# A change to a kernel

A Trainium2 kernel in raw Bass. Each change is traced through the code before it is run; then its result is given, and at the end why.

## The inputs

From the reference program:

~~~python
kernel_name = 'mk_sandwich_d2_jaxref_r8_80c9d9'
~~~

The reference program's inputs, by name, type and shape:

~~~text
L0_attn_x: float32 [4, 1024, 128]
L0_attn_w_q: float32 [128, 1024]
L0_attn_w_k: float32 [128, 1024]
L0_attn_w_v: float32 [128, 1024]
L0_attn_w_u: float32 [1024, 128]
L0_attn_b_u: float32 [128]
L0_ffn_gate_w: float32 [128, 8]
L0_ffn_gate_b: float32 [8]
L0_ffn_rw1: float32 [8, 128, 256]
L0_ffn_rb1: float32 [8, 256]
L0_ffn_rw2: float32 [8, 128, 256]
L0_ffn_rb2: float32 [8, 256]
L0_ffn_rw3: float32 [8, 256, 128]
L0_ffn_rb3: float32 [8, 128]
L0_ffn_sw1: float32 [2, 128, 256]
L0_ffn_sb1: float32 [2, 256]
L0_ffn_sw2: float32 [2, 128, 256]
L0_ffn_sb2: float32 [2, 256]
L0_ffn_sw3: float32 [2, 256, 128]
L0_ffn_sb3: float32 [2, 128]
L1_attn_norm1_w: float32 [128]
L1_attn_norm2_w: float32 [128]
L1_attn_g_wq: float32 [128, 128]
L1_attn_g_kv_down: float32 [128, 32]
L1_attn_g_k_up: float32 [32, 32]
L1_attn_g_v_up: float32 [32, 32]
L1_attn_g_wo: float32 [128, 128]
L1_attn_l_wq: float32 [128, 128]
L1_attn_l_wk: float32 [128, 32]
L1_attn_l_wv: float32 [128, 32]
L1_attn_l_wo: float32 [128, 128]
L1_ffn_norm_gamma: float32 [128]
L1_ffn_slot_norm_gamma: float32 [128]
L1_ffn_slot_embeds: float32 [8, 64, 128]
L1_ffn_w1: float32 [8, 128, 512]
L1_ffn_b1: float32 [8, 512]
L1_ffn_w2: float32 [8, 512, 128]
L1_ffn_b2: float32 [8, 128]
~~~

## The kernel

This version passes the check below. Parts that the changes do not touch are left out, as marked.

~~~python
import numpy as np
import concourse.bass as bass
from concourse import mybir
from contextlib import ExitStack
F32 = mybir.dt.float32
F32R = mybir.dt.float32r
BF16 = mybir.dt.bfloat16
U32 = mybir.dt.uint32
ALU = mybir.AluOpType
ACT = mybir.ActivationFunctionType
AX = mybir.AxisListType
ds = bass.ds
P = 128
BATCH, SEQ, D = 4, 1024, 128
NB = SEQ // P
NBLK = BATCH * NB
HALF = 512
LN_EPS = 1e-5
class Chain:
    def __init__(self, eng, sem, base=0):
        self.eng, self.sem, self.base, self.n = eng, sem, base, 0
# ... lines 22 to 26 left out
def split_passes(hi_lo_a, hi_lo_b):
    (ah, al), (bh, bl) = hi_lo_a, hi_lo_b
    return [(ah, bh), (ah, bl), (al, bh)]
NORM_STEPS = 2 * NB + 5
def layernorm_parts(dve, chain, x_of, out_of, t, count):
    def statistics(blks):
        for blk in blks:
            chain.did(dve.bn_stats(t.stats[:, blk, :], x_of(blk)))
    def variance():
# ... lines 36 to 38 left out
        chain.did(dve.tensor_tensor(t.gap[:], mean_e, mean_o, ALU.subtract))
        chain.did(dve.tensor_tensor(t.twice[:], mean_e, mean_o, ALU.add))
        chain.settle()
        chain.did(dve.scalar_tensor_tensor(t.gap[:], t.gap[:], 0.25, t.gap[:], ALU.mult, ALU.mult))
        chain.did(dve.tensor_scalar(t.mean[:], t.twice[:], 0.5, None, ALU.mult))
        chain.settle()
        dve.scalar_tensor_tensor(t.var[:], t.square[:], 1.0 / D, t.gap[:], ALU.mult, ALU.add).then_inc(t.var_ready, 1)
    def normalize(blks):
        dve.wait_ge(t.rstd_ready, count + 1)
        for blk in blks:
            chain.did(dve.tensor_scalar(out_of(blk), x_of(blk), t.mean[:, blk:blk + 1], t.rstd[:, blk:blk + 1],
                                        ALU.subtract, ALU.mult))
# ... lines 51 to 53 left out
def layernorm(*args):
    for part in layernorm_parts(*args):
        part()
# ... lines 57 to 59 left out
class NormTiles:
    def __init__(self, ctx, nc, name):
        sb = lambda n, shape: ctx.enter_context(nc.sbuf_tensor(f"{name}_{n}", shape, F32))
        sem = lambda n: ctx.enter_context(nc.semaphore(f"{name}_{n}"))
        self.stats = sb("stats", [P, NB, 6])
        self.square, self.gap, self.twice, self.mean, self.var, self.rstd = (
            sb(n, [P, NB]) for n in ("square", "gap", "twice", "mean", "var", "rstd"))
# ... lines 67 to 77 stand in the diff
    with eng.Fori(0, PAIRS // 2 - 1) as q:
        for par, pair in ((1, q * 2 + 1), (0, q * 2 + 2)):
            run(par, pair, q + 2, False, True, b, ())
    run(1, PAIRS - 1, 0, False, False, b, extra)
def attention_layer0(nc, g):
    with ExitStack() as ctx:
        def sb(name, shape, dt=F32):
            return ctx.enter_context(nc.sbuf_tensor("a_" + name, shape, dt))
        def pb(name, shape):
            return ctx.enter_context(nc.psum_tensor("a_" + name, shape, F32))
        def sem(name):
            sems.append(nc.alloc_semaphore(name="a_" + name))
            return sems[-1]
        sems = []
# ... lines 92 to 99 stand in the diff
        xT_lo = sb("xT_lo", [P, SEQ], F32R)
        q_st = [[sb(f"q_st{i}{h}", [P, SEQ], F32R) for h in range(2)] for i in range(2)]
        k_hh = [[sb(f"k_hh{i}{h}", [P, SEQ], F32R) for h in range(2)] for i in range(2)]
        k_ll = [[sb(f"k_ll{i}{h}", [P, SEQ], F32R) for h in range(2)] for i in range(2)]
        v_sb = [sb(f"v{i}", [P, NB, P]) for i in range(2)]
        probs = [sb(f"probs{i}", [P, 2, SEQ]) for i in range(2)]
        probsT = [sb(f"probsT{i}", [P, 2, SEQ]) for i in range(2)]
        outT = sb("outT", [P, PAIRS, SEQ])
        r_bc = [sb(f"r_bc{i}", [P, P]) for i in range(2)]
        neg_max, row_sum, row_inv = (sb(n, [P, NB, 2]) for n in ("neg_max", "row_sum", "row_inv"))
        norm = NormTiles(ctx, nc, "a_norm")
        scores = [pb(f"scores{h}", [P, SEQ]) for h in range(2)]
        tr = [pb(f"tr{i}", [P, HALF]) for i in range(2)]
        o_ps = pb("o_ps", [P, HALF])
        p_ps = pb("p_ps", [P, HALF])
# ... lines 115 to 120 stand in the diff
        scored, max_ready, exp_done = sem("scored"), sem("max_ready"), sem("exp_done")
        tr_done, tr_out = sem("tr_done"), [sem("tr_out_act"), sem("tr_out_dve")]
        inv_ready, inv_bc, inv_sb = sem("inv_ready"), sem("inv_bc"), sem("inv_sb")
        pv_done, out_kept = sem("pv_done"), sem("out_kept")
        y_done, y_used = sem("y_done"), sem("y_used")
        with nc.Block() as block:
            @block.sync
            def _(sp):
                def fetch(batches, signal):
                    src = g.inputs["L0_attn_x"][batches[0]:batches[-1] + 1].rearrange("b (t p) n -> p (b t) n", p=P)
                    sp.dma_start(g.x[:, batches[0] * NB:(batches[-1] + 1) * NB, :], src).then_inc(signal, 16)
# ... lines 132 to 135 left out
                sp.dma_start(w_u[:], g.inputs["L0_attn_w_u"].rearrange("(t p) n -> p t n", p=P)).then_inc(x_loaded, 16)
                sp.dma_start(b_u[:], g.inputs["L0_attn_b_u"].partition_broadcast(P)).then_inc(x_loaded, 16)
            @block.scalar
            def _(act):
                act.wait_ge(loaded, 3 * 16)
                for n in range(3):
                    act.activation(w_hl[:, 2 * n, :], raw[:, n, :], ACT.Copy).then_inc(split_hi, 1)
# ... lines 143 to 146 left out
            def _(dve):
                dve.wait_ge(first_x_loaded, 16)
                layernorm(dve, Chain(dve, norm.chain), lambda blk: g.x[:, blk, :], lambda blk: x_norm[:, blk, :], norm, 0)
                for n in range(3):
                    dve.wait_ge(split_hi, n + 1)
                    dve.tensor_tensor(w_hl[:, 2 * n + 1, :], raw[:, n, :],
                                      w_hl[:, 2 * n, :].bitcast(F32), ALU.subtract).then_inc(split_lo, 1)
                dve.wait_ge(split_lo, 3)
        CHAIN = 2 * NORM_STEPS + 1
        LAST_TURN = BANK_TURNS - 1
        with nc.Block() as block:
            @block.sync
# ... lines 159 to 178 stand in the diff
                    inverse_root(pool, norm, g.minus_half[:, 0:NB], n + 1)
            @block.tensor
# ... lines 181 to 194 stand in the diff
                    else:
# ... lines 196 to 202 stand in the diff
                    last.then_inc(proj_done, 1)
                def score(par, i, n, k, h):
                    width = (i + 1) * P
                    pe.wait_ge(exp_done, n * (2 * NB) + (2 * k - 1 + h if k else 0))
                    q = q_st[par][h][:, i * P:(i + 1) * P]
                    for c in range(0, width, HALF):
                        e = min(c + HALF, width)
                        pe.matmul(scores[h][:, c:e], q, k_hh[par][h][:, c:e], start=True, stop=False)
                        last = pe.matmul(scores[h][:, c:e], q, k_ll[par][h][:, c:e], start=False,
                                         stop=e < width)
                    last = pe.matmul(scores[h][:, i * P:width], g.ident_bf[:], g.mask_qk[:],
# ... lines 214 to 225 left out
                def spread(i, step):
                    pe.wait_ge(out_kept, step)
                    pe.wait_ge(inv_ready, step + 1)
                    for h in range(2):
                        last = pe.matmul(o_ps[h * A_HD:(h + 1) * A_HD, P:2 * P],
                                         row_inv[:, i, h:h + 1].to_broadcast([P, A_HD]), g.ident[:],
                                         start=True, stop=True)
                    last.then_inc(inv_bc, 1)
                def weigh(par, i, n, step, turns):
# ... lines 235 to 237 left out
                    for j in range(i + 1):
                        for h in range(2):
                            rows = slice(h * A_HD, (h + 1) * A_HD)
                            last = pe.matmul(o_ps[rows, 0:P], v_sb[par][:, j, rows],
                                             probsT[i % 2][:, h, j * P:(j + 1) * P], start=j == 0, stop=j == i)
                    last.then_inc(pv_done, 1)
                def attend(par, pair, loads, first, more, b, extra):
                    n = b * PAIRS + pair
                    turns = 0
# ... lines 247 to 252 stand in the diff
                        i = NB - 1 - k
                        if k:
                            turn(i + 1, n, k - 1, turns, 0)
                        score(par, i, n, k, 0)
# ... lines 257 to 262 left out
                        if k == 0:
                            projections(GROUPS_OF_STEP[k][:1])
                        score(par, i, n, k, 1)
                        if k:
                            projections(GROUPS_OF_STEP[k][:1])
                            if k == 1:
                                pe.wait_ge(proj_hi, n * GROUPS + GROUPS)
# ... lines 270 to 272 left out
                        projections(GROUPS_OF_STEP[k][1:])
# ... lines 274 to 278 left out
                    weigh(par, 0, n, n * NB + NB - 1, BANK_TURNS)
                def input_turned(b, chained):
                    pe.wait_ge(norm.chain, chained)
                    for c in range(2):
                        pe.wait_ge(tr_out[c], b * (PAIRS * BANK_TURNS))
                        for t in range(4):
                            last = pe.transpose(tr[c][:, t * P:(t + 1) * P], x_norm[:, c * 4 + t, :], g.ident[:])
                        last.then_inc(xT_done, 1)
                def output_block(blk):
                    c, t = blk // 4, blk % 4
                    for hp in range(PAIRS):
                        last = pe.matmul(scores[0][:, blk * P:(blk + 1) * P], outT[:, hp, blk * P:(blk + 1) * P],
                                         w_u[:, hp, :], start=hp == 0, stop=hp == PAIRS - 1)
                    if t == 3:
                        last.then_inc(y_done, 1)
                def input_projected(b, between):
                    between(0)
                    pe.wait_ge(xT_hi_done, b * 2 + 2)
                    pe.wait_ge(xT_lo_done, b * 2 + 2)
                    for k in range(GROUPS):
                        project(0, k, b * (PAIRS // 2) + 1, b * PAIRS)
                        between(k + 1)
                input_turned(0, NORM_STEPS)
                input_projected(0, lambda k: None)
                first_pair(attend, 0)
                with pe.Fori(0, BATCH - 1) as b:
                    other_pairs(pe, attend, b)
                    turn_last(b * PAIRS + PAIRS - 1)
                    weigh_last(1, b * PAIRS + PAIRS - 1)
                    input_turned(b + 1, b * CHAIN + 2 * NORM_STEPS)
                    pe.wait_ge(out_kept, b * (PAIRS * NB) + PAIRS * NB)
                    input_projected(b + 1, lambda k: output_block(k) if k < NB else None)
                    pe.wait_ge(y_used, b * 2 + 2)
                    first_pair(attend, b + 1)
                other_pairs(pe, attend, BATCH - 1)
                turn_last(BATCH * PAIRS - 1)
                weigh_last(1, BATCH * PAIRS - 1)
                pe.wait_ge(out_kept, BATCH * PAIRS * NB)
                for blk in range(NB):
                    output_block(blk)
            def keep_turned_groups(eng, bank, i, n, turns, h):
                m = h * ((i + 4) // 4)
                for c in range(0, i + 1, 4):
                    if m % 2 == bank:
                        width = min(4, i + 1 - c) * P
                        eng.wait_ge(tr_done, n * (2 * BANK_TURNS) + 2 * turns + m + 1)
                        out = probsT[i % 2][:, h, c * P:c * P + width]
                        if bank:
                            ins = eng.tensor_copy(out, tr[bank][:, 0:width])
                        else:
                            ins = eng.activation(out, tr[bank][:, 0:width], ACT.Copy)
                        ins.then_inc(tr_out[bank], 1)
                    m += 1
            @block.scalar
            def _(act):
# ... lines 334 to 343 stand in the diff
                                       ACT.Copy).then_inc(proj_hi, 1)
                def exponentials(i, n, k, h):
                    act.wait_ge(max_ready, n * (2 * NB) + 2 * k + h + 1)
                    width = (i + 1) * P
                    act.activation(probs[i % 2][:, h, 0:width], scores[h][:, 0:width], ACT.Exp,
                                   bias=neg_max[:, i, h:h + 1],
                                   accum_out=row_sum[:, i, h:h + 1]).then_inc(exp_done, 1)
                def attend(par, pair, loads, first, more, b, extra):
                    n = b * PAIRS + pair
# ... lines 353 to 356 left out
                    for k in range(NB):
# ... lines 358 to 362 left out
                        if k == 0:
                            if not first:
                                keep_last(n - 1)
                            projections(GROUPS_OF_STEP[k][:1])
                        exponentials(i, n, k, 0)
                        if k:
                            projections(GROUPS_OF_STEP[k][:1])
                        exponentials(i, n, k, 1)
                        projections(GROUPS_OF_STEP[k][1:])
# ... lines 372 to 374 left out
                def keep_inverse(i, step):
                    act.wait_ge(inv_bc, step + 1)
                    act.activation(r_bc[i % 2][:], o_ps[:, P:2 * P], ACT.Copy).then_inc(inv_sb, 1)
# ... lines 378 to 380 left out
                def keep_input(b):
                    for c in range(2):
                        act.wait_ge(xT_done, b * 2 + c + 1)
                        act.activation(xT_hi[:, c * HALF:(c + 1) * HALF], tr[c][:], ACT.Copy).then_inc(xT_hi_done, 1)
                    for k in range(GROUPS):
                        keep_projection(0, k, b * PAIRS)
                keep_input(0)
                first_pair(attend, 0)
                with act.Fori(0, BATCH - 1) as b:
                    other_pairs(act, attend, b)
                    keep_last(b * PAIRS + PAIRS - 1)
                    keep_input(b + 1)
                    first_pair(attend, b + 1)
                other_pairs(act, attend, BATCH - 1)
                keep_last(BATCH * PAIRS - 1)
            @block.vector
            def _(dve):
# ... lines 398 to 413 stand in the diff
                                      negate=True).then_inc(max_ready, 1)
                def attend(par, pair, loads, first, more, b, extra):
                    n = b * PAIRS + pair
                    turns = 0
# ... lines 418 to 420 left out
                    for k in range(NB):
# ... lines 422 to 428 left out
                        if k == 0:
                            if not first:
                                keep_last(n - 1)
                            projections(GROUPS_OF_STEP[k][:1])
# ... lines 433 to 436 left out
                        if k:
                            projections(GROUPS_OF_STEP[k][:1])
                        elif not first:
                            keep_output(0, pair - 1, n * NB - 1)
                        projections(GROUPS_OF_STEP[k][1:])
                        if k:
                            keep_output(i + 1, pair, n * NB + k - 1)
# ... lines 444 to 448 left out
                def keep_output(i, pair, step):
                    dve.wait_ge(pv_done, step + 1)
                    dve.tensor_tensor(outT[:, pair, i * P:(i + 1) * P], o_ps[:, 0:P], r_bc[i % 2][:],
                                      ALU.mult).then_inc(out_kept, 1)
# ... lines 453 to 455 left out
                def keep_input(b):
                    for c in range(2):
                        cols = slice(c * HALF, (c + 1) * HALF)
                        dve.wait_ge(xT_hi_done, b * 2 + c + 1)
                        dve.tensor_tensor(xT_lo[:, cols], tr[c][:], xT_hi[:, cols].bitcast(F32),
                                          ALU.subtract).then_inc(xT_lo_done, 1)
                    for k in range(GROUPS):
                        keep_low_part(0, k, b * PAIRS)
                def finish_pairs(b):
                    invert(0, b * PAIRS + PAIRS - 1, NB - 1)
                    keep_last(b * PAIRS + PAIRS - 1)
                    keep_output(0, PAIRS - 1, b * (PAIRS * NB) + PAIRS * NB - 1)
# ... lines 468 to 471 left out
                def add_bias(b):
                    for c in range(2):
                        dve.wait_ge(y_done, b * 2 + c + 1)
                        src = scores[0][:, c * HALF:(c + 1) * HALF].rearrange("p (t n) -> p t n", t=4)
                        dve.tensor_tensor(y[:, 4 * c:4 * c + 4, :], src, b_u[:].unsqueeze(1).to_broadcast([P, 4, D]),
                                          ALU.add).then_inc(y_used, 1)
                    dve.wait_ge(y_used, b * 2 + 2)
                def finish_batch(b, chain, count):
                    y_of = lambda blk: y[:, blk, :]
                    x_all = g.x[:, ds(b * NB, NB), :]
# ... lines 482 to 500 left out
                for part in finish_batch(BATCH - 1, chain, BATCH * 2 - 1):
                    part()
# ... lines 503 to 506 left out
HID = 256
HB = HID // P
CHUNKS = NBLK * P // HALF
TOP = 8
def mixture_layer0(nc, g):
    with ExitStack() as ctx:
        def sb(name, shape, dt=F32):
            return ctx.enter_context(nc.sbuf_tensor("m_" + name, shape, dt))
        def sem(name):
            return ctx.enter_context(nc.semaphore("m_" + name))
        w12 = sb("w12", [P, EXPERTS, 2, HID])
        w3 = sb("w3", [P, EXPERTS, HB, D])
        w_hl = [sb(f"w_hl{i}", [P, 2, 2, HID], F32R) for i in range(2)]
# ... lines 520 to 526 left out
        xT_hi = sb("xT_hi", [P, NBLK * P], F32R)
        xT_lo = sb("xT_lo", [P, NBLK * P], F32R)
# ... lines 529 to 541 left out
        with ExitStack() as pctx:
# ... lines 543 to 555 left out
            tr = [pctx.enter_context(nc.psum_tensor(f"m_tr{i}", [P, HALF], F32)) for i in range(2)]
            lg_ps = pctx.enter_context(nc.psum_tensor("m_lg_ps", [EXPERTS, SEQ], F32))
            lgt_ps = pctx.enter_context(nc.psum_tensor("m_lgt_ps", [P, HALF], F32))
# ... lines 559 to 561 left out
            with nc.Block() as block:
                @block.sync
                def _(sp):
# ... lines 565 to 567 left out
                    for out, src in small:
                        sp.dma_start(out, src).then_inc(small_loaded, 16)
                    with nc.allow_non_contiguous_dma(reason="biases, one value per partition"):
                        for e0, n, letter in ((0, E_ROUTED, "r"), (E_ROUTED, E_SHARED, "s")):
                            for j in range(2):
                                src = g.inputs[f"L0_ffn_{letter}b{j + 1}"].rearrange("e (h p) -> p (e h)", p=P)
                                sp.dma_start(b12[:, j, e0:e0 + n, :].rearrange("p e h -> p (e h)"),
                                             src).then_inc(loaded, 16)
# ... lines 576 to 587 left out
                def _(pe):
                    with pe.Fori(0, BATCH) as b:
# ... lines 590 to 595 left out
                        for c in range(2):
                            pe.wait_ge(xT_lo_done, b * 2 + c + 1)
                            cols = ds(b * SEQ + c * HALF, HALF)
                            todo = split_passes((gate_hl[:, 0, :], gate_hl[:, 1, :]), (xT_hi[:, cols], xT_lo[:, cols]))
                            for n, (a, r) in enumerate(todo):
                                last = pe.matmul(lg_ps[0:E_ROUTED, c * HALF:(c + 1) * HALF], a, r, start=n == 0, stop=n == 2)
# ... lines 602 to 622 left out
                def _(act):
                    act.wait_ge(small_loaded, 5 * 16)
                    act.activation(gate_hl[:, 0, :], gate_w[:], ACT.Copy).then_inc(prepared, 1)
                    with act.Fori(0, BATCH) as b:
                        for c in range(2):
                            act.wait_ge(xT_done, b * 2 + c + 1)
                            act.activation(xT_hi[:, ds(b * SEQ + c * HALF, HALF)], tr[c][:],
                                           ACT.Copy).then_inc(xT_hi_done, 1)
# ... lines 631 to 633 left out
                        act.activation(lg[:, ds(b * NB, NB), :], lgt_ps[:, 0:NB * E_ROUTED].rearrange(
                            "p (t e) -> p t e", t=NB), ACT.Copy).then_inc(lg_kept, 1)
                    act.wait_ge(gexp_ready, 1)
                    act.activation(g_exp[:], diff[:], ACT.Exp).then_inc(gexp_done, 1)
                    for b in range(BATCH):
                        act.wait_ge(gates_turned, b + 1)
                        act.activation(gatesT[b % 2][:], gt_ps[b % 2][:], ACT.Copy).then_inc(gatesT_kept, 1)
                @block.vector
                def _(dve):
                    dve.wait_ge(prepared, 2)
                    dve.tensor_tensor(gate_hl[:, 1, :], gate_w[:], gate_hl[:, 0, :].bitcast(F32),
                                      ALU.subtract).then_inc(prepared, 1)
                    with dve.Fori(0, BATCH) as b:
                        chain = Chain(dve, norm.chain, b * NORM_STEPS)
                        layernorm(dve, chain, lambda blk: g.x[:, b * NB + blk, :], lambda blk: x_norm[:, blk, :], norm, b)
                        for c in range(2):
                            cols = ds(b * SEQ + c * HALF, HALF)
                            dve.wait_ge(xT_hi_done, b * 2 + c + 1)
                            dve.tensor_tensor(xT_lo[:, cols], tr[c][:], xT_hi[:, cols].bitcast(F32),
                                              ALU.subtract).then_inc(xT_lo_done, 1)
# ... lines 654 to 659 left out
                    chain.did(dve.tensor_tensor(diff[:, :, 0:E_ROUTED], lg[:],
                                                largest.to_broadcast([P, NBLK, E_ROUTED]), ALU.subtract))
                    dve.tensor_tensor(diff[:, :, E_ROUTED:], top[:, :, 1:2], largest, ALU.subtract
# ... lines 663 to 675 left out
                    chain.did(dve.tensor_tensor(weight[:, :, 1:2], weight[:, :, 0:1], g_exp[:, :, E_ROUTED:], ALU.mult))
# ... lines 677 to 689 left out
        with ExitStack() as ectx:
# ... lines 691 to 696 left out
            part = [esb(f"part{i}", [P, 4, D]) for i in range(2)]
# ... lines 698 to 712 left out
            with nc.Block() as block:
                @block.gpsimd
                def _(pool):
                    def split_hi(par, e):
                        pool.tensor_copy(w_hl[par][:, 0], w12[:, e]).then_inc(w_hi_done, 1)
# ... lines 718 to 729 left out
                def _(pe):
                    def expert(par, q, more):
                        e = q * 2 + par
                        def chunks(t, before):
                            pe.wait_ge(w_split, e + 1)
                            def raise_(c, h):
                                cols = ds(t * (2 * HALF) + c * HALF, HALF)
                                unit = c * HB + h
                                pe.wait_ge(glu_done, before * HB + (1 if unit == 3 else 0))
                                for j in range(2):
                                    w = [w_hl[par][:, s, j, h * P:(h + 1) * P] for s in range(2)]
                                    todo = split_passes(w, (xT_hi[:, cols], xT_lo[:, cols]))
# ... lines 742 to 774 left out
                def _(dve):
                    def expert(par, q, more):
                        e = q * 2 + par
                        def chunks(t, before, ends=()):
                            def gate_up(c, h):
                                unit = c * HB + h
                                dve.wait_ge(silu_done, before * HB + unit + 1)
                                dve.scalar_tensor_tensor(glu[c][h][:], up[up_of[unit]][1][:], bias[par][:, 1, h:h + 1],
                                                         silu[unit][:],
                                                         ALU.add, ALU.mult).then_inc(glu_done, 1)
                            def weigh(c):
                                dve.wait_ge(down_done, before + c + 1)
                                dve.wait_ge(added, before)
                                dve.tensor_tensor(part[c][:], down[c][:].rearrange("p (t n) -> p t n", t=4),
                                                  gates[:, ds(t * 8 + c * 4, 4), e].unsqueeze(2).to_broadcast([P, 4, D]),
                                                  ALU.mult).then_inc(weighed, 1)
                                sums = acc[:, ds(t * 8 + c * 4, 4), :]
                                dve.wait_ge(weighed, before + c + 1)
                                dve.tensor_tensor(sums, sums, part[c][:], ALU.add).then_inc(added, 1)
# ... lines 794 to 818 left out
                    def split_lo(par, e):
                        dve.wait_ge(w_hi_done, e * 2 + 2)
                        dve.tensor_tensor(w_hl[par][:, 1], w12[:, e], w_hl[par][:, 0].bitcast(F32),
                                          ALU.subtract).then_inc(w_split, 1)
                    split_lo(0, 0)
                    experts(dve, expert)
HEADS, KV, HD = 16, 4, 8
GQ = HEADS // KV
LAT = 32
WINDOW = 32
QK = (HEADS + KV) * HD
SLOT = 32
# ... lines 831 to 834 left out
def attention_layer1(nc, g, local):
    tag = "l_" if local else "g_"
    with ExitStack() as ctx:
        def sb(name, shape, dt=F32):
            return ctx.enter_context(nc.sbuf_tensor(tag + name, shape, dt))
        def sem(name):
            return ctx.enter_context(nc.semaphore(tag + name))
# ... lines 842 to 849 left out
        qk = sb("qk", [P, NB, QK])
        squares = sb("squares", [P, NB, QK])
        part = [sb(f"part{i}", [P, NB * QK // 2]) for i in range(4)]
# ... lines 853 to 864 left out
        outT = [sb(f"outT{i}", [P, SEQ]) for i in range(2)]
# ... lines 866 to 868 left out
        s_ps = [ctx.enter_context(nc.psum_tensor(f"{tag}s_ps{i}", [P, SEQ], F32)) for i in range(2)]
        o_ps = ctx.enter_context(nc.psum_tensor(f"{tag}o_ps", [P, SEQ], F32))
        x_ps = ctx.enter_context(nc.psum_tensor(f"{tag}x_ps", [P, SEQ], F32))
# ... lines 872 to 947 left out
        with nc.Block() as block:
            @block.gpsimd
            def _(pool):
                def prepare(x):
# ... lines 952 to 956 left out
                    pool.tensor_tensor(parts[2], even, spread(sin), ALU.mult).then_inc(half_rot, 1)
                    pool.tensor_tensor(parts[3], odd, spread(cos), ALU.mult).then_inc(half_rot, 1)
# ... lines 959 to 967 left out
            def _(pe):
# ... lines 969 to 987 left out
                def project(x, c):
# ... lines 989 to 991 left out
                    for t in range(NB // 2):
                        blk = c * (NB // 2) + t
                        out = x_ps[:, t * 256:t * 256 + 192]
                        rows = slice(blk * P, (blk + 1) * P)
# ... lines 996 to 1008 left out
                def attend(b, first, last_batch):
# ... lines 1010 to 1029 left out
                    def score(n, unit):
# ... lines 1031 to 1035 left out
                        cols = query_cols(kb) if together == 1 else [(kb * P, query_cols(kb)[-1][1])]
# ... lines 1037 to 1049 left out
                    def weigh(n, chunks):
                        h, kb = n // NB, n % NB
                        cols = query_cols(kb)
# ... lines 1053 to 1112 left out
            def keep_qT_kT(eng, bank, b):
                cols = slice(bank * HALF, (bank + 1) * HALF)
# ... lines 1115 to 1117 left out
                for h in range(KV):
                    rows = slice(h * SLOT, (h + 1) * SLOT)
                    last = keep(kT[h][rows, cols], x_ps[rows, cols])
                last.then_inc(kT_kept[bank], 1)
                for j in range(GQ):
                    eng.wait_ge(qT_done, b * GQ + j + 1)
                    keep(qT[j][:, cols], (o_ps, x_ps)[j % 2][:, cols]).then_inc(qT_kept[bank], 1)
            @block.scalar
            def _(act):
                def keep_input(x):
                    act.wait_ge(normedT_done, x + 1)
                    act.activation(normedT[:], x_ps[:], ACT.Copy).then_inc(normedT_kept, 1)
                def keep_latent(x):
                    act.wait_ge(lat_done, x + 1)
                    act.activation(latT[:], x_ps[0:LAT, :], ACT.Copy).then_inc(lat_kept, 1)
                def keep_qk(x, c):
                    act.wait_ge(qkv_done, x * 2 + c + 1)
                    src = x_ps[:].rearrange("p (t n) -> p t n", t=NB // 2)
                    act.activation(qk[:, 4 * c:4 * c + 4, :], src[:, :, 0:QK], ACT.Copy).then_inc(qk_kept, 1)
                def square(x):
                    act.wait_ge(qk_kept, x * 2 + 2)
                    act.activation(squares[:], qk[:], ACT.Square).then_inc(squared, 1)
# ... lines 1140 to 1142 left out
                def high_parts(x, chained):
                    def k_part(r):
                        act.wait_ge(chain, chained)
                        act.activation(slots(k_slots)[:, :, :, r, :], k_of, ACT.Copy).then_inc(k_hi, 1)
                    def q_part(j, r):
                        act.activation(slots(q_slots[j])[:, :, :, r, :], q_of(j), ACT.Copy).then_inc(q_hi, 1)
# ... lines 1149 to 1160 left out
                def attend(b, first, last):
# ... lines 1162 to 1169 left out
                    for n in range(STEPS):
                        kb = n % NB
                        together = heads_at_once(kb)
                        for unit in range(GQ // together):
# ... lines 1174 to 1180 left out
                            src = s_ps[u % 2][:, kb * P:SEQ].unsqueeze(1)
                            if together > 1:
                                src = s_ps[u % 2][:].rearrange("p (j n) -> p j n", j=together)[:, :, 0:width]
                            act.activation(out, src, ACT.Exp, scale=float(HD) ** -0.5).then_inc(exp_done, 1)
# ... lines 1185 to 1190 left out
                    act.activation(attT[:], x_ps[:], ACT.Copy).then_inc(attT_kept, 1)
                batches(act, prepare, attend)
            @block.vector
            def _(dve):
                def normalize(x, own):
# ... lines 1196 to 1204 left out
                    dve.tensor_scalar(ss_h[:], ss_h[:], 1.0 / D, RMS_EPS, ALU.mult, ALU.add).then_inc(var_ready, 1)
                    dve.wait_ge(rs_ready, x + 1)
                    own.did(dve.tensor_tensor(normed[:], hidden, rs_h[:].unsqueeze(2).to_broadcast([P, NB, D]), ALU.mult))
                def rotate(x, own):
                    for c in range(2):
                        dve.wait_ge(qk_kept, x * 2 + c + 1)
                        src = x_ps[:].rearrange("p (t n) -> p t n", t=NB // 2)[:, :, QK:192]
                        dve.tensor_copy(v_next[:, 4 * c:4 * c + 4, :], src).then_inc(v_kept, 1)
                    own.did(dve.tensor_tensor(parts[0], even, spread(cos), ALU.mult))
                    own.did(dve.tensor_tensor(parts[1], odd, spread(sin), ALU.mult))
                def sum_rotation(x, own):
# ... lines 1216 to 1218 left out
                    dve.tensor_scalar(ssq[:], ssq[:], 1.0 / HD, RMS_EPS, ALU.mult, ALU.add).then_inc(qk_var, 1)
# ... lines 1220 to 1263 left out
                def attend(b, first, last):
# ... lines 1265 to 1272 left out
                    for h in range(KV):
                        dve.wait_ge(pv_done, b * STEPS + h * NB + NB)
                        dve.tensor_copy(outT[h % 2][:], o_ps[:]).then_inc(o_kept, 1)
# ... lines 1276 to 1279 left out
                        for j in range(GQ):
                            head = (h * GQ + j) * HD
# ... lines 1282 to 1312 left out
def soft_mixture(nc, g, out):
    with ExitStack() as ctx:
        def sb(name, shape, dt=F32):
            return ctx.enter_context(nc.sbuf_tensor("s_" + name, shape, dt))
        def sem(name):
            return ctx.enter_context(nc.semaphore("s_" + name))
# ... lines 1319 to 1334 left out
        with ExitStack() as lctx:
# ... lines 1336 to 1345 left out
            tr = [lctx.enter_context(nc.psum_tensor(f"s_tr{i}", [P, SEQ], F32)) for i in range(2)]
# ... lines 1347 to 1363 left out
            with nc.Block() as block:
# ... lines 1365 to 1451 left out
                def place(u, c):
                    src = tr[u % 2][:, c * HALF:(c + 1) * HALF].rearrange("p (t n) -> p t n", t=4)
# ... lines 1454 to 1458 left out
                def _(act):
                    def high_part(x):
                        act.wait_ge(input_turned, x + 1)
                        act.activation(xT[0][:], tr[1][:], ACT.Copy).then_inc(xT_hi_done, 1)
                    def batch(b, last):
                        def move(u):
                            to, src = place(u, 0)
                            act.wait_ge(tr_done, b * UNITS + u + 1)
                            act.activation(to(b), src, ACT.Copy).then_inc(read_act, 1)
                        for u in range(UNITS):
# ... lines 1469 to 1479 left out
                            if u - 1 == MIX_SLOTS:
                                act.wait_ge(slots_done, b + 1)
                                act.activation(slotsT[:, :, b, :], tr[0][:, 0:SLOTS].rearrange("p (e s) -> p e s", e=SE),
                                               ACT.Copy).then_inc(read_act, 1)
# ... lines 1484 to 1487 left out
                    act.activation(snT[0][:], logits[0][:, 0:SLOTS], ACT.Copy).then_inc(hi_done, 1)
                    batches(act, high_part, batch)
                @block.vector
                def _(dve):
                    def prepare_parts(x, own):
# ... lines 1493 to 1498 left out
                        def scale():
# ... lines 1500 to 1514 left out
                    def batch(b, last):
# ... lines 1516 to 1518 left out
                        def move(u):
                            to, src = place(u, 1)
                            dve.wait_ge(tr_done, b * UNITS + u + 1)
                            dve.tensor_copy(to(b), src).then_inc(read_dve, 1)
# ... lines 1523 to 1569 left out
        with ExitStack() as ectx:
# ... lines 1571 to 1650 left out
            with nc.Block() as block:
# ... lines 1652 to 1681 left out
                def _(act):
                    def take(par, b):
                        act.activation(eo_b[par][:], slot_out[:, :, b, :], ACT.Copy).then_inc(eo_ready, 1)
                    with act.Fori(0, BATCH // 2) as pair:
                        for par in range(2):
                            take(par, pair * 2 + par)
                        for par in range(2):
                            b = pair * 2 + par
                            act.wait_ge(mixT_done, b + 1)
                            act.activation(mixedT[:], flat(mixT_ps), ACT.Copy).then_inc(mixT_kept, 1)
                @block.vector
                def _(dve):
                    with dve.Fori(0, BATCH) as b:
# ... lines 1695 to 1697 left out
                        dve.tensor_tensor(mixed[:], flat(mix_ps).rearrange("p (t n) -> p t n", t=NB),
                                          inv_c[:, ds(b * NB, NB)].unsqueeze(2).to_broadcast([P, NB, D]),
                                          ALU.mult).then_inc(mix_kept, 1)
# ... lines 1701 to 1723 left out
def build(nc, aps, out, stop=9, start=0):
    g = Shared()
    g.inputs = aps
    with ExitStack() as ctx:
        def sb(name, shape, dt=F32):
            return ctx.enter_context(nc.sbuf_tensor(name, shape, dt))
# ... lines 1730 to 1740 left out
        with nc.Block() as block:
            @block.sync
            def _(sp):
                sp.dma_start(g.ident[:], g.inputs["c_ident"]).then_inc(const_loaded, 16)
                for n, (src, width) in enumerate(masks):
                    sp.dma_start(staged[n][:, 0:width], src).then_inc(const_loaded, 16)
# ... lines 1747 to 1791 left out
~~~

## The check

Each version is built for the chip and then run in the instruction-level simulator with its race detector on. The run must end, and the outputs must be finite and agree with the reference within bounds. A version can fail by a data race, a semaphore race, a deadlock, NaN or inf, wrong values, a read of memory that it has not written, or a refusal by the build. The simulator fills memory that was never written with NaN and refuses most reads of bytes that still belong to an earlier tile.

## Change 1, to the kernel above

~~~diff
--- before.py
+++ after.py
@@ -67,11 +67,11 @@
         self.var_ready, self.rstd_ready, self.chain = sem("var_ready"), sem("rstd_ready"), sem("chain")
 A_HEADS, A_HD = 16, 64
 PAIRS = A_HEADS // 2
-QK_GROUPS, V_GROUPS = 8, 2
+QK_GROUPS, V_GROUPS = 4, 2
 GROUPS = QK_GROUPS + V_GROUPS
 KEYS_SCALE = 1.0 / A_HD
 BANK_TURNS = sum((i + 4) // 4 for i in range(NB))
-GROUPS_OF_STEP = [(0,), (1, 2), (3,), (4,), (5,), (6, 7), (8,), (9,)]
+GROUPS_OF_STEP = [(k,) if k < GROUPS else () for k in range(NB)]
 def first_pair(run, b, extra=()):
     run(0, 0, 1, True, True, b, extra)
 def other_pairs(eng, run, b, extra=()):
@@ -92,8 +92,8 @@
         w_hl = sb("w_hl", [P, 6, D * 8], F32R)
         w_u = sb("w_u", [P, PAIRS, D])
         b_u = sb("b_u", [P, D])
-        w_pair = [sb(f"w_pair{i}", [P, 4, 2, P], F32R) for i in range(2)]
-        wv_pair = [sb(f"wv_pair{i}", [P, 2, P], F32R) for i in range(2)]
+        w_pair = [sb(f"w_pair{i}", [P, 6, P], F32R) for i in range(2)]
+        q_lo = sb("q_lo", [P, SEQ], F32R)
         x_norm = sb("x_norm", [P, NB, D])
         y = sb("y", [P, NB, D])
         xT_hi = sb("xT_hi", [P, SEQ], F32R)
@@ -115,6 +115,7 @@
         raw = outT
         first_x_loaded, x_loaded = sem("first_x_loaded"), sem("x_loaded")
         loaded, split_hi, split_lo = sem("loaded"), sem("split_hi"), sem("split_lo")
+        moved = sem("moved")
         pair_loaded = [sem(f"pair_loaded{i}") for i in range(2)]
         xT_done, xT_hi_done, xT_lo_done = sem("xT_done"), sem("xT_hi_done"), sem("xT_lo_done")
         proj_done, proj_hi, proj_lo = sem("proj_done"), sem("proj_hi"), sem("proj_lo")
@@ -159,20 +160,30 @@
             def _(sp):
                 def fetch(par, pair, b, q, projected):
                     sp.wait_ge(proj_done, projected)
-                    for n in range(4):
-                        head_cols = w_hl[:, n, ds(pair * P, P)].bitcast(F32).rearrange("p (h c) -> p h c", h=2)
-                        for t in range(2):
-                            sp.dma_start(w_pair[par][:, n, :, t * A_HD:(t + 1) * A_HD].bitcast(F32),
-                                         head_cols).then_inc(pair_loaded[par], 16)
-                    sp.dma_start(wv_pair[par][:].bitcast(F32),
-                                 w_hl[:, 4:6, ds(pair * P, P)].bitcast(F32)).then_inc(pair_loaded[par], 16)
+                    sp.dma_start(w_pair[par][:].bitcast(F32), w_hl[:, :, ds(pair * P, P)].bitcast(F32)
+                                 ).then_inc(pair_loaded[par], 16)
+                def move(par, n):
+                    def to_other_half(h, out, src):
+                        own, other = (slice(t * A_HD, (t + 1) * A_HD) for t in (h, 1 - h))
+                        sp.dma_start(out[other, :].bitcast(F32), src[own, :].bitcast(F32)).then_inc(moved, 16)
+                    sp.wait_ge(proj_lo, n * QK_GROUPS + QK_GROUPS // 2)
+                    for h in range(2):
+                        to_other_half(h, q_st[par][h], q_lo)
+                    sp.wait_ge(proj_lo, n * QK_GROUPS + QK_GROUPS)
+                    for h in range(2):
+                        for stack in (k_hh, k_ll):
+                            to_other_half(h, stack[par][h], stack[par][h])
                 with sp.Fori(0, BATCH) as b:
                     base = b * (PAIRS * GROUPS)
                     fetch(0, 0, b, 0, base)
                     fetch(1, 1, b, 0, base)
+                    move(0, b * PAIRS)
                     with sp.Fori(0, PAIRS // 2 - 1) as q:
                         fetch(0, q * 2 + 2, b, q, base + (q * 2 + 1) * GROUPS)
+                        move(1, b * PAIRS + q * 2 + 1)
                         fetch(1, q * 2 + 3, b, q, base + (q * 2 + 2) * GROUPS)
+                        move(0, b * PAIRS + q * 2 + 2)
+                    move(1, b * PAIRS + PAIRS - 1)
             @block.gpsimd
             def _(pool):
                 with pool.Fori(0, 2 * BATCH - 1) as n:
@@ -181,14 +192,14 @@
             def _(pe):
                 def project(par, k, loads, before):
                     if k == 0:
-                        pe.wait_ge(pair_loaded[par], loads * (9 * 16))
+                        pe.wait_ge(pair_loaded[par], loads * 16)
                     pe.wait_ge(proj_hi, before * GROUPS + k)
                     pe.wait_ge(proj_lo, before * QK_GROUPS + min(k, QK_GROUPS))
                     w = w_pair[par]
                     if k < QK_GROUPS:
-                        qk, head, half = k // 4, k // 2 % 2, k % 2
+                        qk, half = k // 2, k % 2
                         cols = slice(half * HALF, (half + 1) * HALF)
-                        w_hi, w_lo = (w[:, 2 * qk + part, head, :] for part in range(2))
+                        w_hi, w_lo = (w[:, 2 * qk + part, :] for part in range(2))
                         todo = split_passes((w_hi, w_lo), (xT_hi[:, cols], xT_lo[:, cols]))
                         for n, (a, r) in enumerate(todo):
                             last = pe.matmul(p_ps[:], a, r, start=n == 0, stop=n == len(todo) - 1)
@@ -196,7 +207,7 @@
                         for t in range(4):
                             blk = (k - QK_GROUPS) * 4 + t
                             toks = slice(blk * P, (blk + 1) * P)
-                            todo = split_passes((xT_hi[:, toks], xT_lo[:, toks]), (wv_pair[par][:, 0, :], wv_pair[par][:, 1, :]))
+                            todo = split_passes((xT_hi[:, toks], xT_lo[:, toks]), (w[:, 4, :], w[:, 5, :]))
                             for n, (a, r) in enumerate(todo):
                                 last = pe.matmul(p_ps[:, t * P:(t + 1) * P], a, r,
                                                  start=n == 0, stop=n == len(todo) - 1)
@@ -247,6 +258,7 @@
                     def projections(groups):
                         for k in groups if more else ():
                             project(1 - par, k, b * (PAIRS // 2) + loads, n + 1)
+                    pe.wait_ge(moved, n * (6 * 16) + 6 * 16)
                     pe.wait_ge(proj_hi, n * GROUPS + QK_GROUPS)
                     pe.wait_ge(proj_lo, n * QK_GROUPS + QK_GROUPS)
                     for k in range(NB):
@@ -334,10 +346,12 @@
                 def keep_projection(par, k, before):
                     act.wait_ge(proj_done, before * GROUPS + k + 1)
                     if k < QK_GROUPS:
-                        qk, head, half = k // 4, k // 2 % 2, k % 2
-                        out = (q_st, k_hh)[qk][par][head][:, half * HALF:(half + 1) * HALF]
-                        act.activation(out, p_ps[:], ACT.Copy,
-                                       scale=KEYS_SCALE if qk else 1.0).then_inc(proj_hi, 1)
+                        qk, half = k // 2, k % 2
+                        for head in range(2):
+                            rows = slice(head * A_HD, (head + 1) * A_HD)
+                            out = (q_st, k_hh)[qk][par][head][rows, half * HALF:(half + 1) * HALF]
+                            last = act.activation(out, p_ps[rows, :], ACT.Copy, scale=KEYS_SCALE if qk else 1.0)
+                        last.then_inc(proj_hi, 1)
                     else:
                         t = (k - QK_GROUPS) * 4
                         act.activation(v_sb[par][:, t:t + 4, :], p_ps[:].rearrange("p (t n) -> p t n", t=4),
@@ -398,16 +412,19 @@
                 def keep_low_part(par, k, before):
                     if k >= QK_GROUPS:
                         return
-                    qk, head, half = k // 4, k // 2 % 2, k % 2
+                    qk, half = k // 2, k % 2
                     cols = slice(half * HALF, (half + 1) * HALF)
                     dve.wait_ge(proj_hi, before * GROUPS + k + 1)
-                    if qk:
-                        dve.scalar_tensor_tensor(k_ll[par][head][:, cols], p_ps[:], KEYS_SCALE,
-                                                 k_hh[par][head][:, cols].bitcast(F32), ALU.mult,
-                                                 ALU.subtract).then_inc(proj_lo, 1)
-                    else:
-                        low = q_st[par][head][A_HD:P, cols]
-                        dve.tensor_tensor(low, p_ps[A_HD:P, :], low.bitcast(F32), ALU.subtract).then_inc(proj_lo, 1)
+                    for head in range(2):
+                        rows = slice(head * A_HD, (head + 1) * A_HD)
+                        if qk:
+                            last = dve.scalar_tensor_tensor(k_ll[par][head][rows, cols], p_ps[rows, :], KEYS_SCALE,
+                                                            k_hh[par][head][rows, cols].bitcast(F32), ALU.mult,
+                                                            ALU.subtract)
+                        else:
+                            last = dve.tensor_tensor(q_lo[rows, cols], p_ps[rows, :],
+                                                     q_st[par][head][rows, cols].bitcast(F32), ALU.subtract)
+                    last.then_inc(proj_lo, 1)
                 def maximum(i, n, k, h):
                     dve.wait_ge(scored, n * (2 * NB) + 2 * k + h + 1)
                     dve.tensor_reduce(neg_max[:, i, h:h + 1], scores[h][:, 0:(i + 1) * P], AX.X, ALU.max,
~~~

### Trace

1. Hunks in order.
 - Constants: QK_GROUPS 8 to 4, so GROUPS goes from 10 to 6. GROUPS_OF_STEP becomes (0,),(1,),...,(5,),(),().
 - Buffers: `w_pair` becomes [P, 6, P], `wv_pair` goes, `q_lo` [P, SEQ] arrives.
 - New semaphore `moved`.
 - Sync: `fetch` is one DMA per pair. `move` makes six SBUF-to-SBUF DMAs per pair, from `q_lo`, `k_hh` and `k_ll`.
 - PE `project`: pair_loaded count 16 per load, qk = k // 2, weights `w[:, 2 * qk + part, :]`, V weights `w[:, 4/5, :]`.
 - PE `attend`: a wait on `moved`.
 - ACT `keep_projection`: two half-partition activations per group.
 - DVE `keep_low_part`: two half-partition operations per group.

2. Space. The old tiles took 2 * 4096 + 2 * 1024 = 10240 bytes per partition. The new ones take 2 * 3072 + 4096 = 10240. Growth is zero.

3. Is the value layout right? `w_hl` slots are 2n for hi and 2n+1 for lo, so slots 0,1 are q, 2,3 are k and 4,5 are v. Columns pair*128 to +128 hold two heads of 64, so p_ps rows 0:64 are head 0 and rows 64:128 are head 1. `q_st[par][h]` gets hi in its own rows, and the DMA puts `q_lo[own]` in the other rows. `k_hh[h]` and `k_ll[h]` are copied onto their other half. The 128-row contraction then gives (q_hi + q_lo)(k_hi + k_lo) for each head. The mathematics holds, and both rows of each half are written before use.

4. Are the operands legal? Starts are partitions 0 and 64, with input and output on the same rows. The DVE operations have one PSUM input and one SBUF input in the same quadrant. The DMA views are F32 to F32 of shape [64, 1024], so there is no cast. Nothing is refused here.

5. Is `q_lo`, a single buffer, overwritten while a move still reads it? DVE writes `q_lo` for pair n+1 only after `proj_hi`, which follows ACT, which follows PE `project` inside attend n. That comes after `pe.wait_ge(moved, n * (6 * 16) + 6 * 16)`. For n=0 the wait is 96, all six DMAs. For the first pair of batch 1 (n=8), projections follow attend 7, which waited for 768. Closed by that wait.

6. Can the six DMAs sharing `moved` be counted wrongly? The only waiter asks for the full total through pair n. The moves of pair n+1 need `proj_lo` of pair n+1, which lies behind that same PE wait. So no later increment can fill an earlier count, which is the hazard the Trainium skill's DMA page warns of.

7. Do the moves overwrite `q_st`/`k_hh` rows that PE still reads for pair n-2? The moves wait on `proj_lo` of pair n. That sits behind `proj_done` of matmuls issued in attend n-1 or, for the first pair of a later batch, in `input_projected` after it, so after all scores of n-2, and PE matmuls complete in program order. `proj_lo` n*4+2 also implies `proj_hi` of both q groups, and n*4+4 implies the k groups. Ordered.

8. Does the sync queue block itself? Batch 0: fetch 0, fetch 1, move pair 0 (proj_lo 2, then 4), fetch pair 2 (proj_done 6), move pair 1 (proj_lo 8, produced in attend 0), fetch pair 3 (proj_done 12, attend 0), move pair 2 (attend 1). Middle trip q=1: fetch 4 at 18, move 3, fetch 5 at 24, move 4. Last, q=2: fetch 6, move 5, fetch 7, move 6, then move 7 after the loop. Each needs only work that the earlier ones released. `pair_loaded` counts are 1*16, 2*16 and so on, one DMA per load. No cycle here.

9. GROUPS_OF_STEP covers groups 0..5 in steps 0..5. Steps 6 and 7 are empty, and the `[:1]` and `[1:]` slices of an empty tuple are harmless. In PE step 1, `proj_hi >= n * GROUPS + GROUPS` asks for groups finished before attend n. Some step lines are left out of the print, but all three engines take the same tuple.

10. Who else loops over GROUPS? The unchanged `input_projected` has `between(0)` and then `for k in range(GROUPS): project(...); between(k + 1)`. With GROUPS = 6 the arguments are 0,1,2,3,4,5,6. With the old value 10 they ran 0..10, and the lambda `output_block(k) if k < NB else None` covered 0..7. Now block 7 is never issued inside the batch loop.

11. What does a missing block 7 do? `output_block` signals only at `if t == 3: last.then_inc(y_done, 1)`, that is for blk 3 and blk 7. In trip b=0, blocks 0..6 give `y_done` = 1. DVE `add_bias(0)`: c=0 waits for y_done 1, passes, and raises `y_used` to 1. c=1 waits for `y_done >= b * 2 + c + 1` = 2.

12. Could another increment bring `y_done` to 2? The only other caller shown is the loop `for blk in range(NB): output_block(blk)` after the Fori, which PE has not reached. PE, right after `input_projected(1, ...)`, executes `pe.wait_ge(y_used, b * 2 + 2)` = 2. `y_used` stays at 1 because DVE is stuck on y_done 2. PE waits on DVE and DVE waits on PE, in the first trip, on every schedule. `first_pair(attend, 1)` never starts, so ACT and sync stall too.

13. Does anything fail before this point? Two same-engine half operations share one increment on the last. ACT and DVE queues are strict FIFO per the Trainium skill's PSUM page, and the halves touch disjoint partitions. The p_ps bank is read by ACT, then by DVE after `proj_hi`, then rewritten by PE after both `proj_hi` and `proj_lo`. Nothing there breaks earlier.

14. Weighing. The moves, the layout and the new semaphore are sound as far as the printed lines show. The certain fault is the seven-block output schedule that follows from GROUPS = 6 in `input_projected`. It should stop the first trip of the batch loop, with PE on `y_used` 2 and DVE on `y_done` 2. The forecast is a deadlock.

Verdict before the run: it deadlocks (chance of passing: 3 in 100).

### Result

The version deadlocked.

~~~text
DeadlockException: Deadlock detected!
simulate(): machine quiescent with 9 timeline(s) still parked — deadlock:
  Core 0: DVE waits for PE, PE waits for DVE.
  The program has branches, so an instruction said to be still to come may never run.
  Core 0: DVE is stuck at I-6540 (TensorTensor, kernel.py:493): a_y_done (Sem130) is 1 and must be >= 2. PE I-2295 (Matmult, kernel.py:302) adds 1 on each pass of its loop, and PE is stuck in that loop at I-17862; 2 more instructions would add to it.
  Core 0: PE is stuck at I-17862 (FusedRegOps, just before kernel.py:221): a_y_used (Sem131) is 1 and must be >= 2. DVE I-6538 (TensorTensor, kernel.py:493) adds 1 on each pass of its loop, and DVE is stuck in that loop at I-6540; 3 more instructions would add to it.
  Core 0: SP is stuck at I-215 (DMACopy, kernel.py:168): a_proj_lo (Sem118) is 36 and must be >= 38. DVE I-5739 (TensorTensor, kernel.py:425) adds 1 on each pass of its loop, and DVE is stuck in that loop at I-6540; 23 more instructions would add to it.
  Core 0: ACT is stuck at I-4954 (Activation, kernel.py:353): a_proj_done (Sem116) is 54 and must be >= 55. PE I-797 (Matmult, kernel.py:205) adds 1 on each pass of its loop, and PE is stuck in that loop at I-17862; 35 more instructions would add to it.
  C
~~~

## Trying a fix

Steps 10 to 12 already found this fault: `GROUPS` = 6 ends the `between` calls at 6, so block 7 never raises `a_y_done` from 1 to 2, and PE stays on `a_y_used` 1 of 2. The repair must issue block 7 before that wait. The message is cut after ACT.

~~~diff
--- before.py
+++ after.py
@@ -311,4 +311,6 @@
                         project(0, k, b * (PAIRS // 2) + 1, b * PAIRS)
                         between(k + 1)
+                    for k in range(GROUPS + 1, NB):
+                        between(k)
                 input_turned(0, NORM_STEPS)
                 input_projected(0, lambda k: None)
~~~

The added loop calls `between(7)` once, so both signals of `output_block` come in every trip; the first call's lambda still does nothing. `proj_lo` at 36 shows that DVE finishes the next input's low parts before `add_bias`, so the later block should close no cycle. No space or semaphore is added. The remaining risk is a left-out line that assumes ten groups, or a race later in the batch loop that the deadlock hid. Chance of passing: 88 in 100.

The patched version passed the check.

The run confirms that the added `between(7)` removes the deadlock and that nothing behind it fails in the simulator; the patched version was not run on a chip. It is a cure: block 7's matmuls and their increment are back in every trip. The moves and the six groups stay. Given up is only the interleaving of the last blocks: 6 and 7 now follow the last projection group.

## Why change 1 failed

The rule comes from the code. `input_projected` makes GROUPS + 1 calls of `between`, and they must cover all NB = 8 blocks, above all block 7, one of the two whose last matmul carries an increment. Before the change, ten groups gave eleven calls, and the guard `if k < NB` dropped the surplus. A chip would hang as well: no instruction PE or DVE can reach raises either semaphore.

The trace in hindsight. The forecast was right, and steps 10 to 12 decided it.

The stalled values of SP and ACT, 36 and 54, fit nine pairs of 4 and 6 groups. Those two engines are starved and are not part of the cycle.

Step 9 rests partly on left-out step lines. Step 8's order of fetches and moves is borne out by the first run as far as pair 8. The patched version keeps the moves and `q_lo` and passes, which settles the doubts of steps 5 to 7 for the simulator only.

To carry over. When a change lowers a loop count that also drives interleaved work through a callback, list the callback's arguments for the new count and check that they still reach the last item, above all the one that carries the semaphore increment.
